# A change to a kernel

A Trainium2 kernel in raw Bass. Each change is traced through the code before it is run; then its result is given, and at the end why.

## The inputs

From the reference program:

~~~python
kernel_name = 'mk_adj_preln_d1_adj_512_b7adfb'
_drawn_inputs = setup_inputs
def setup_inputs(seed: int = 0):
    np.random.seed(seed)
    _w = jnp.asarray
    def _rec_inputs():
        import jax
        import jax.numpy as jnp
        _gk = jax.random.key(seed)
        x = -0.0002928 + 1 * jax.random.normal(jax.random.fold_in(_gk, 1), (2708, 512), jnp.float32)
        _a = jax.random.bernoulli(jax.random.fold_in(_gk, 2), 0.0118168, (2708, 2708))
        _a = jnp.logical_or(_a, jnp.swapaxes(_a, -1, -2))
        _a = jnp.logical_or(_a, jnp.eye(2708, dtype=bool))
        _af = _a.astype(jnp.float32)
        _af = _af * jax.random.uniform(jax.random.fold_in(_gk, 3), (2708, 2708), jnp.float32, 0.05, 1)
        adj = _af
        return x, adj
    x, adj = _rec_inputs()
    def _L0_gnn_setup():
        import jax, jax.numpy as jnp
        import numpy as np
        N, NFEAT, NHID = (8192, 512, 1024)
        def _gc(x, adj, W, b):
            return adj @ (x @ W) + b
        key = jax.random.key(seed)
        ks = jax.random.split(key, 8)
        def glorot(k, shape):
            bound = 1.0 / np.sqrt(shape[0])
            return jax.random.uniform(k, shape, jnp.float32, -bound, bound)
        return {'x': jax.random.normal(ks[0], (N, NFEAT), jnp.float32), 'adj': jax.random.uniform(ks[1], (N, N), jnp.float32), 'W1': glorot(ks[2], (NFEAT, NHID)), 'b1': glorot(ks[3], (NHID,)), 'W2': glorot(ks[4], (NHID, NHID)), 'b2': glorot(ks[5], (NHID,)), 'W3': glorot(ks[6], (NHID, NFEAT)), 'b3': glorot(ks[7], (NFEAT,))}
    _L0_gnn_all = _L0_gnn_setup()
    _L0_gnn_in = {k: v for k, v in _L0_gnn_all.items() if k in ('W1', 'b1', 'W2', 'b2', 'W3', 'b3', )}
    del _L0_gnn_all
    return {
        "x": x,
        "adj": adj,
        "L0_gnn_W1": _L0_gnn_in["W1"],
        "L0_gnn_b1": _L0_gnn_in["b1"],
        "L0_gnn_W2": _L0_gnn_in["W2"],
        "L0_gnn_b2": _L0_gnn_in["b2"],
        "L0_gnn_W3": _L0_gnn_in["W3"],
        "L0_gnn_b3": _L0_gnn_in["b3"],
    }
def setup_inputs(seed=0):
    import zlib
    import numpy as np
    out = dict(_drawn_inputs(seed))
    spreads = {}
    factors = {'L0_gnn_b1': 29.652, 'L0_gnn_b2': 200.0, 'L0_gnn_b3': 200.0}
    for name, (base, spread) in spreads.items():
        noise = np.random.default_rng([zlib.crc32(name.encode()), seed]).standard_normal(out[name].shape)
        drawn = base * np.exp(spread * noise) if base else spread * noise
        out[name] = jnp.asarray(drawn.astype(out[name].dtype))
    for name, factor in factors.items():
        out[name] = (out[name] * factor).astype(out[name].dtype)
    return out
~~~

## The kernel

This version passes the check below. Parts that the changes do not touch are left out, as marked.

~~~python
from contextlib import ExitStack
import concourse.bass as bass
from concourse import mybir
F32 = mybir.dt.float32
F32R = mybir.dt.float32r
ALU = mybir.AluOpType
ACT = mybir.ActivationFunctionType
P = 128
BANK = 512
EPS = 1e-5
STEP = 32
PAIRS = 10
FULL = 21
SHORT = 21
REST = 74
TAIL = 2 * REST - P
EXTRA = PAIRS
ORDER = (1, 2, 3, 4, 5, 6, 0, 7, 8, 9)
EARLY = 8
BLOCKS1 = [b for t in ORDER for b in (t, t + PAIRS)] + [20, SHORT]
BLOCKS = [b for t in ORDER[:EARLY] + (EXTRA,) + ORDER[EARLY:] for b in ((20, 21) if t == EXTRA else (t, t + PAIRS))]
# ... lines 22 to 28 stand in the diff
HALF = sum(WIDTH)
STRIDE = 1360
DIRECT = {0: (0, 0), 1: (1, 0), 6: (1, 1)}
X11, X12, S2, S3, S1, X22, S4 = range(7)
H1_PLACE = {S2: 0, S3: 1, S4: 2, S1: 3, X22: 4}
HOLD = {S2: 3, S3: 2, S1: 1, X22: 0}
EXTRA_PLACE = {X11: 0, X12: 2, X22: 3, S2: 4, S3: 5, S4: 6, S1: 7}
W2_PLACE = {X11: 0, X12: 1, S3: 2, S1: 3, X22: 4, S2: 5, S4: 6}
# ... lines 37 to 42 left out
PAIR_BUFS = 3
LATE_BLOCKS = (3, 5)
LAG = 5
def pair_of(block):
    return EXTRA if block >= 2 * PAIRS else block % PAIRS
def first_node(block):
    return block * P
def block_runs(block):
    first = first_node(block)
# ... lines 52 to 54 left out
        self.kind, self.cut = kind, cut
# ... lines 56 to 58 left out
        self.block = self.part = self.pair = self.chunk = self.half = self.k = None
# ... lines 60 to 62 left out
        self.phase, self.chunk, self.part, self.banks = phase, chunk, part, banks
        self.tiles, self.tail, self.left = [], None, None
        self.extra = None
        self.block = None
        self.done = []
        self.before = []
        self.free_drained = self.free_copied = None
class Plan:
    def __init__(self):
        self.steps, self.groups = [], []
        self.cuts = self.lows = self.slots = self.tails = 0
        self.raws, self.first_raw = 1, 1
        self.raw_user = [None] * (RAW + 1)
        self.done = self.drained = self.copied = self.stat = self.relu = self.comb = self.final = 0
# ... lines 77 to 80 left out
        self.stored, self.owed = {}, set()
# ... lines 82 to 86 left out
    def later(self, cuts, emit):
        at = self.cuts + cuts
        self.pending.append((at, emit))
        self.pending.sort(key=lambda q: q[0])
    def tile(self, kind, ring, loads=1, low=True):
# ... lines 92 to 108 left out
        before = self.raw_user[j.raw]
# ... lines 110 to 124 left out
        assert buf not in self.owed
# ... lines 126 to 134 left out
        self.stored[buf] = self.stored.get(buf, 0) + 16
# ... lines 136 to 153 left out
def columns_chunk(block):
    first = first_node(block)
# ... lines 156 to 159 left out
        self.kind, self.cut, self.ready = kind, cut, cut + 1
# ... lines 161 to 165 left out
def plan_pass1():
    tiles, steps, raws, used = [], [], 0, 0
# ... lines 168 to 177 left out
        before = raw_user[j.raw % RAW1]
# ... lines 179 to 188 left out
        q.block, q.q = block, len(xs)
# ... lines 190 to 192 left out
    for c in range(CHUNKS):
        mine = []
        for n, b in enumerate(BLOCKS1[:-1]):
            second = take_x(b) if c == 0 and n == 1 else None
            j = tile("adj")
            j.chunk, j.block, j.n = c, b, n
            first = c == 0 and n == 0
# ... lines 200 to 232 left out
            if c == 1 and n % 2 == 1 and 2 < n < 18:
# ... lines 234 to 236 left out
                steps.append(("cut", w))
            if c > 0 and n == 0:
                steps.append(("drain", c - 1))
        by_chunk.append(mine)
    steps.append(("drain", CHUNKS - 1))
    assert sum(j.kind == "weight" for j in tiles) == 8
    return tiles, steps, by_chunk, tails, xs
def plan_main():
    p = Plan()
    p.done = 8 * CHUNKS
    p.drained = p.copied = 4 * CHUNKS
    at = {"rotation": 1, "stage": 0, "tail_freed": [p.done, p.done]}
    def spread_in(extra):
        if extra:
            extra.pop(0)()
    def tail_step(g, c):
# ... lines 253 to 258 stand in the diff
                b = g.block
                p.drained += 2
                g.free_drained = p.drained
                turn, side = divmod(j, 2)
                p.relu += 1
# ... lines 264 to 269 stand in the diff
                elif side == 0:
                    p.stationary("h1", b, X11, turn, side)
                else:
                    p.stationary("h1", b - PAIRS, X12, turn, side)
                    p.comb += 4
                    p.steps.append(("combine", ("h1", b - PAIRS, turn, p.stat, p.comb - 4)))
            return go
        for j, b in enumerate(BLOCKS):
            g = p.group("h1", None, None, [(2 * j) % 8, (2 * j + 1) % 8])
            g.block = b
            t = p.tile("h1", True, len(block_runs(b)))
# ... lines 281 to 284 left out
            p.later({20: LATE_BLOCKS[0], 21: LATE_BLOCKS[1]}.get(j, lag), emit(g, j))
    def pass2():
# ... lines 287 to 293 left out
        def load_extra(part):
            first = p.tile("extra2", False)
            second = p.tile("extra2", False, low=False)
# ... lines 297 to 300 left out
        for part in range(7):
            if part == 0:
                extra = [lambda: None] * 2 + [lambda: load_extra(X11)] + [lambda: None] * 4 + [lambda: load_extra(X12)]
            elif part < 6:
                extra = [lambda i=part + 1: load_extra(i)] + [lambda t=t, i=part + 1: load_h1(i, t) for t in ORDER]
            else:
                extra = [lambda q=q, i=i: load_w2(i, q) for i in (X11, X12, S2) for q in range(4)]
            for c in range(CHUNKS):
                first = 4 * (at["rotation"] % 2)
# ... lines 310 to 330 left out
                p.later(LAG, lambda g=g: drain2(g))
            assert not extra
        at["pass2_end"] = last_of["end", 6]
    def drain2(g):
        part, c = g.part, g.chunk
        p.count_drains(g, range(4), 2 if part == 4 else 1)
        bufs = busy = None
        if part in (1, 4):
# ... lines 339 to 345 left out
        p.steps.append(("drain", (g, bufs, busy, p.drained)))
        if bufs:
            number = p.drained
# ... lines 349 to 357 left out
    def w2_phase():
# ... lines 359 to 365 left out
        for c in range(CHUNKS):
            for part in range(7):
                first = 4 * (at["rotation"] % 2)
                at["rotation"] += 1
                g = p.group("w2", c, part, [first + m for m in range(4)])
                extra = []
                if c == 0 and part in ahead:
                    extra = [lambda q=q, i=ahead[part]: load_w2(i, q) for q in range(4)]
                if c == 2 and part > 2:
                    extra = [lambda k=k: load_w3(k) for k in (12 - 2 * part, 13 - 2 * part)]
# ... lines 376 to 386 left out
                p.later(4, lambda g=g: drain_w2(g, (0, 1)))
                p.later(7, lambda g=g: drain_w2(g, (2, 3)))
    def drain_w2(g, ms):
        part = g.part
# ... lines 391 to 398 left out
        p.steps.append(("drain", (g, ms, busy, spare)))
        if part == 1:
            at["paced", g.chunk] = p.drained
        if finals:
            number = p.drained
            p.owed |= set(finals)
            def relu():
# ... lines 406 to 415 left out
    def w3_phase(lag):
# ... lines 417 to 426 left out
        def combined(pair, bufs):
            combine(pair, bufs)
            for part, which, row in ((S1, 1, 1), (S3, 0, 1), (S2, 0, 0), (S4, 1, 0)):
                p.stationary("w3", pair, part, bufs[which], row)
        def emit(g, j):
            def go():
                b = g.block
                if EARLY <= pair_of(b) < PAIRS:
                    buf = ("stash", 2 * (b % PAIRS - EARLY) + b // PAIRS)
                else:
                    buf = ("pair", j % 3)
                reuse = None
                if buf[0] == "pair" and j >= 3:
                    reuse = p.stat_of["w3", pair_of(BLOCKS[j - 3]), S4]
                p.copied += 1
                p.ready_of["w3", b] = p.copied
                g.free_copied = p.copied
                p.steps.append(("block", (g, buf, reuse)))
                while carry:
# ... lines 446 to 452 stand in the diff
                    p.comb += 4
                    n = p.comb - 4
                    carry.append(lambda: p.steps.append(("combine", ("w3", EXTRA, bufs, None, n))))
                elif PAIRS <= b < PAIRS + EARLY:
# ... lines 457 to 459 left out
                elif b == BLOCKS[-1]:
                    a, z = [(("stash", 2 * q), ("stash", 2 * q + 1)) for q in (0, 1)]
                    for part, which, row in ((X11, 0, 0), (X12, 1, 0), (X22, 1, 1)):
                        for pair, bufs in ((8, a), (9, z)):
                            late.append(lambda part=part, which=which, row=row, pair=pair, bufs=bufs:
                                        p.stationary("w3", pair, part, bufs[which], row))
# ... lines 466 to 478 left out
        for j, b in enumerate(BLOCKS):
# ... lines 480 to 482 left out
                t = p.tile("w3", True, len(block_runs(b)))
# ... lines 484 to 488 left out
            p.later(due - p.cuts, emit(g, j))
        return late
    def pass3(late):
        at["rotation"] = 2
        p.first_raw = 0
        ends, w3_end = [], p.groups[-1].done[-1]
        for c in range(CHUNKS):
            for part in range(7):
# ... lines 497 to 499 left out
                for i, t in enumerate(ORDER):
                    j = p.tile("moving", True)
                    j.chunk, j.part, j.pair = c, part, t
                    g.tiles.append(j)
                    p.release(j, g, False)
                    if i == 0:
# ... lines 506 to 512 stand in the diff
                        k.place_freed = ("group", ends[n - 2] if n > 1 else w3_end)
                        g.extra = k
                k = p.tile("left", True, low=False)
# ... lines 516 to 518 left out
                ends.append(g.done[-1])
                at["tail_freed"][g.tail[0] % 2] = g.done[-1]
                p.emit_due()
                p.later(LAG, lambda g=g: drain3(g))
        assert not late
    def drain3(g):
        part = g.part
# ... lines 526 to 529 left out
        p.steps.append(("drain", (g, busy)))
        for where, half, side, last in {1: [(4, 0, 0, 1)],
# ... lines 532 to 534 left out
            p.steps.append(("finish", (g.chunk, where, half, side, g.free_drained)))
        if finals:
            number = g.free_drained
# ... lines 538 to 550 left out
def gcn_kernel(nc, x, xT, adjT, adjX, W1, W2, W3, b1, b2T, b3T, outT, TS, TX, P1, P2, HS, HX, W2S, H2, HX3):
    N, F = x.shape
    H = W1.shape[1]
    KF, KH = F // P, H // P
    REP = P
# ... lines 556 to 559 left out
    steps = plan.steps
# ... lines 561 to 591 left out
    S = place("S", [P, PAIRS, 7, 2, QUARTER], F32R, 0)
# ... lines 593 to 599 left out
    ring = place("ring", [P, RING, 2, BANK], F32R, ring_at)
# ... lines 601 to 607 left out
    pair_buf = place("pair_buf", [P, PAIR_BUFS, 2, H], F32, z)
# ... lines 609 to 640 left out
    with ExitStack() as ctx:
        def sem(name):
            return ctx.enter_context(nc.semaphore(name))
# ... lines 644 to 677 left out
        drained = sem("drained")
        copied = sem("copied")
        first_half_in = sem("first_half_in")
        relu_done = sem("relu_done")
# ... lines 682 to 688 stand in the diff
        kept_stored = [sem(f"kept_stored{i}") for i in range(PAIR_BUFS)]
        sums_stored = [sem(f"sums_stored{i}") for i in range(PAIR_BUFS)]
        e_stored = [sem(f"e_stored{i}") for i in range(8)]
        g_stored = [sem(f"g_stored{i}") for i in range(4)]
# ... lines 693 to 698 left out
        block = ctx.enter_context(nc.Block())
        def stored_sem(buf):
            return {"e": e_stored, "g": g_stored, "u": u_stored, "v": v_stored}[buf[0]][buf[1]]
        def buffer(buf):
            kind, i = buf
            return {"pair": pair3, "stash": stash}[kind][:, i, :]
        def x_tile(q):
            return (rep[0:REP, :], slice(0, REP)) if q.block == SHORT else (xin[:, q.block, 1, :], slice(0, P))
        def x_column(n, which):
            rows = slice(0, REP if xs1[n].block == SHORT else P)
# ... lines 709 to 732 left out
        def held_count(j):
            first = 8 * CHUNKS + 4 * KF + j.chunk * 4 * KF + (0 if j.part in (S2, S3) else 2 * KF)
            return first + 2 * j.pair + (1 if j.part in (S3, S1) else 2)
        def stationary(a):
            phase, pair, part = a[0:3]
            if phase == "h1":
                turn, side = a[3:5]
                src = pair_buf[:, turn % PAIR_BUFS, side, :]
                out = h1_stat(part)
                return out[:, pair, 0, :], out[:, pair, 1, :], src[:, 0:F]
            src = buffer(a[3])
# ... lines 744 to 746 left out
        first_cuts = [a for kind, a in steps[:2] if kind == "cut"]
        w3_stats = plan.stat_of["w3", 9, S4]
        w3_early = plan.stat_of["w3", 7, S4]
        h1_groups = [g for g in groups if g.phase == "h1"]
        w3_groups = [g for g in groups if g.phase == "w3"]
        pass3_groups = [g for g in groups if g.phase == "pass3"]
        extra_turn = BLOCKS.index(20) // 2
# ... lines 754 to 760 stand in the diff
        def store_stacked(engine, first, second, tile, stored):
            engine.dma_start(first, tile).then_inc(stored, 16)
# ... lines 763 to 788 stand in the diff
                    for i in range(2)]
        def wait_cut(engine, j):
            if j.low is None:
                engine.wait_ge(hi_done, j.cut + 1)
            else:
                engine.wait_ge(lo_done, j.low)
        @block.sync
        def _(sp):
            def load_x(q):
                b = q.block
                if b == SHORT:
                    sp.wait_ge(warmed, 3)
                    for r in range(3):
                        sp.dma_start(rep[r * STEP:r * STEP + TAIL, :], x[b * P:N, :]).then_inc(rep_in, 16)
# ... lines 803 to 854 left out
            sp.dma_start(b3_cols[:, :], b3T).then_inc(cols_in, 16)
            sp.wait_ge(lo1_done, tails1[0].ready)
            sp.dma_start(b1_rows[:, :], b1.partition_broadcast(P)).then_inc(b1_in, 16)
            while stores < made_total:
# ... lines 859 to 865 stand in the diff
                    sp.wait_ge(kept_stored[i], kept(i, PAIRS + 1))
                    sp.wait_ge(sums_stored[i], sums(i))
            def extra_rows(part, c, row):
                if part in DIRECT:
                    k, a = DIRECT[part]
                    return adjX[k, row, :, columns(a, c)]
                i = {S2: 3, S3: 1, S1: 0, X22: 2}[part]
                if ("tx", c) not in seen:
                    seen["tx", c] = 1
                    for k in (0, 2):
                        sp.wait_ge(prep_out[k], 32 * (c + 1))
                return TX[row, i, :, within(c)]
            def load(j):
# ... lines 879 to 883 left out
                elif r == 0:
                    sp.wait_ge(g_stored[0], plan.stored["g", 0])
                elif r >= RAW - 1:
                    sp.wait_ge(stage_stored[r - RAW - 1 + STAGES], 16 * CHUNKS)
                if j.kind == "h1":
# ... lines 889 to 893 left out
                    for at_, first, w in block_runs(j.block):
                        sp.dma_start(raw[:, r, :].rearrange("p (k i) -> p k i", k=KF)[:, :, at_:at_ + w],
                                     P1[:, :, first:first + w].rearrange("k p i -> p k i")).then_inc(raw_in[r], 16)
                elif j.kind == "w3":
                    need = columns_chunk(j.block)
                    if need > seen["h2"]:
                        for buf, value in at["h2", need].items():
                            sp.wait_ge(stored_sem(buf), value)
                        seen["h2"] = need
                    for at_, first, w in block_runs(j.block):
                        sp.dma_start(raw[:, r, :].rearrange("p (k i) -> p k i", k=KF)[:, :, at_:at_ + w],
                                     H2[j.half * KF:(j.half + 1) * KF, :, first:first + w]
# ... lines 906 to 911 left out
                elif j.kind == "moving":
                    if "made" not in seen:
                        seen["made"] = 1
                        for i in range(2):
                            sp.wait_ge(made_stored[i], 16 * made_total // 2)
                    sp.dma_start(raw[:, r, 0:WIDTH[j.chunk]], TS[j.pair, :, j.part - 2, within(j.chunk)]) \
                        .then_inc(raw_in[r], 16)
# ... lines 919 to 936 stand in the diff
                        wait_h1()
                    sp.dma_start(raw[:, r, :], HS[j.pair, H1_PLACE[j.part], :, :]).then_inc(raw_in[r], 16)
                elif j.kind == "w2s":
                    where = {X11: (0, 0), X12: (1, 0), X22: (1, 1)}.get(j.part)
                    if where:
                        k = j.pair + where[0] * KF
                        src = W2[k * P:(k + 1) * P, where[1] * F:(where[1] + 1) * F]
# ... lines 944 to 950 left out
                elif j.kind == "p2":
                    k, a = DIRECT[j.part]
                    if ("p2", j.chunk) not in seen:
                        seen["p2", j.chunk] = 1
                        for buf, value in at["p2", j.chunk].items():
                            sp.wait_ge(stored_sem(buf), value)
                    sp.dma_start(raw[:, r, 0:WIDTH[j.chunk]], P2[k * KF + j.pair, :, columns(a, j.chunk)]) \
                        .then_inc(raw_in[r], 16)
# ... lines 959 to 964 stand in the diff
                        sp.wait_ge(tail_lo, n - 1)
                    else:
                        sp.wait_ge(lo1_done, tails1[-1].cut + 1)
# ... lines 968 to 973 left out
            for i in range(8):
                sp.wait_ge(e_stored[i], plan.stored["e", i])
        @block.scalar
        def _(act):
# ... lines 978 to 982 left out
            def centre(n):
                tile, rows = x_tile(xs1[n])
                act.activation(tile, tile, ACT.Relu, bias=x_column(n, "-mean")).then_inc(centred, 1)
            def cut1(j):
                w = WIDTH[j.chunk] if j.chunk is not None else None
                if j.kind == "x":
# ... lines 989 to 991 left out
                    tile, rows = x_tile(j)
# ... lines 993 to 1031 left out
            def cut(j):
# ... lines 1033 to 1053 left out
                if j.kind == "w3w":
                    part = [k for k, i in HOLD.items() if i == j.k // 2][0]
                    for q in (2 * (j.k % 2), 2 * (j.k % 2) + 1):
                        act.wait_ge(lo_done, at["held", 2, part, q].low)
                        if part == S2:
                            act.wait_ge(prep_done, held_count(at["held", 2, X22, q]))
# ... lines 1060 to 1063 left out
            for kind, j in steps1:
# ... lines 1065 to 1071 left out
                for m in range(KF):
                    for a in range(2):
                        i = 8 * c + 2 * m + a
                        s = i % STAGES
                        if a == 0:
# ... lines 1077 to 1079 left out
                            act.copy(stage(s)[:, 0:WIDTH[c]], ps[:, 2 * m, 0:WIDTH[c]]).then_inc(copied, 1)
                            act.wait_ge(copied, 4 * c + m + 1)
# ... lines 1082 to 1085 left out
            for kind, a in steps:
# ... lines 1087 to 1089 left out
                elif kind == "tail":
# ... lines 1091 to 1093 left out
                    if a.phase == "pass3":
                        act.wait_ge(g_stored[1], plan.stored["g", 1])
# ... lines 1096 to 1098 left out
                elif kind == "block" and a[0].phase == "h1":
                    g, turn, side, number, n = a
                    tile = pair_buf[:, turn % PAIR_BUFS, side, :]
                    if g.block == SHORT:
# ... lines 1103 to 1116 stand in the diff
                elif kind == "block":
                    g, buf, reuse = a
                    if g is w3_groups[0]:
                        for i in range(8):
                            act.wait_ge(e_stored[i], at["h2", CHUNKS - 1]["e", i])
                    if reuse:
                        act.wait_ge(stat_lo, reuse)
                    if g.block == SHORT:
                        act.wait_ge(joined, 6)
                        act.copy(buffer(buf)[0:STEP], spill_1[0:STEP, :]).then_inc(copied, 1)
# ... lines 1127 to 1137 stand in the diff
                        b = pair + PAIRS if part == X12 and pair < PAIRS else pair
                        act.wait_ge(relu_done, plan.ready_of["h1", b])
                    else:
                        if pair >= EARLY and part == X11:
                            act.wait_ge(group_done, w3_groups[-1].done[-1])
                        if part in (S1, S2, S3, S4) and pair < PAIRS:
                            act.wait_ge(combined, plan.comb_of["w3", pair, part])
                        else:
                            b = pair + PAIRS if part in (X12, X22) and pair < PAIRS else pair
                            act.wait_ge(copied, plan.ready_of["w3", b])
                    hi, lo, src = stationary(a)
                    act.copy(hi, src).then_inc(stat_hi, 1)
                elif kind == "drain" and a[0].part == 0:
                    g = a[0]
                    c = g.chunk
                    if g.phase == "pass2":
                        for m in range(KF):
                            act.wait_ge(group_done, g.done[m])
                            act.copy(U[:, m, within(c)], ps[:, g.banks[m], 0:WIDTH[c]]).then_inc(copied, 1)
                        continue
                    ms, busy = a[1:3] if g.phase == "w2" else ((0, 1), a[1])
# ... lines 1159 to 1165 stand in the diff
                            act.wait_ge(e_stored[x + m], busy[i])
                        act.wait_ge(group_done, g.done[m])
                        act.copy(e(x + m, c), ps[:, g.banks[m], 0:WIDTH[c]]).then_inc(copied, 1)
                elif kind == "relu":
                    g, ms, finals, number, n = a
                    act.wait_ge(drained, number)
                    act.wait_ge(cols_in, 32)
                    for m, (which, i) in zip(ms, finals):
                        k = m if g.part in (1, 6) else KF + m
                        tile = e(i, g.chunk) if which == "e" else spill(i, g.chunk)
                        act.activation(tile, tile, ACT.Relu, bias=b2_cols[:, k:k + 1]).then_inc(relu_done, 1)
                elif kind == "store" and a[0].phase == "pass2":
                    g, bufs, number = a
                    c = g.chunk
                    half = 0 if g.part in (1, 5) else 1
                    side = 0 if g.part in (1, 6) else 1
                    act.wait_ge(drained, number)
                    for m, buf in enumerate(bufs):
                        src = {"e": e(buf[1], c), "u": U[:, m, within(c)], "v": V[:, m, within(c)]}[buf[0]]
                        act.dma_start(P2[side * KF + m, :, columns(half, c)], src).then_inc(stored_sem(buf), 16)
                elif kind == "store" and a[0].phase == "w2":
                    g, ms, finals, n = a
                    half = 0 if g.part in (1, 5) else 1
                    act.wait_ge(relu_done, n)
                    for m, (which, i) in zip(ms, finals):
                        k = m if g.part in (1, 6) else KF + m
                        tile = e(i, g.chunk) if which == "e" else spill(i, g.chunk)
                        act.dma_start(H2[k, :, nodes(half, g.chunk)], tile).then_inc(stored_sem((which, i)), 16)
                elif kind == "store":
                    g, finals, number = a
                    half = 0 if g.part in (1, 5) else 1
                    side = 0 if g.part in (1, 6) else 1
                    if g.part in (1, 4):
                        act.wait_ge(finished, plan.final_of[g.chunk, g.part])
                    else:
                        act.wait_ge(drained, number)
# ... lines 1202 to 1208 left out
        def _(dve):
            dve.memset(rep[:, :], 0.0).then_inc(rep_zeroed, 1)
            dve.memset(raw_tail[:, :, :], 0.0).then_inc(zeroed, 1)
            def statistics(n):
                tile, rows = x_tile(xs1[n])
# ... lines 1214 to 1217 left out
                half = 6 * (n % 2)
                dve.bn_stats(stats[rows, half:half + 6], tile).then_inc(stats_done, 1)
                dve.wait_ge(stats_done, n + 1)
                dve.bn_aggr(moments[rows, 2 * n:2 * n + 2], stats[rows, half:half + 6]).then_inc(moments_done, 1)
# ... lines 1222 to 1238 left out
            def cut1(j):
# ... lines 1240 to 1258 left out
                if j.kind == "x":
                    n = j.q
                    dve.wait_ge(newton_done, 3 * (n + 1))
                    if j.block == SHORT:
                        rows = slice(STEP, STEP + TAIL)
# ... lines 1264 to 1276 left out
                elif j.kind == "tail":
                    rows = slice(2 * STEP, REP)
                    dve.tensor_tensor(slot_tail1[rows, :, 0:w], raw_tail[rows, :, 0:w],
                                      slot_tail1[rows, :, 0:w].bitcast(F32), ALU.subtract).then_inc(lo1_done, 1)
# ... lines 1281 to 1322 left out
            for kind, a in steps:
# ... lines 1324 to 1326 left out
                elif kind == "tail":
# ... lines 1328 to 1330 left out
                    rows = slice(0, LOW)
                    dve.tensor_tensor(slot_tail[rows, 0:WIDTH[c]], raw_tail[rows, 0, 0:WIDTH[c]],
                                      slot_tail[rows, 0:WIDTH[c]].bitcast(F32), ALU.subtract).then_inc(tail_lo, 1)
                elif kind == "block" and a[0].phase == "h1":
                    g, turn, side, number, n = a
# ... lines 1336 to 1340 left out
                    if turn >= PAIR_BUFS and side == 0:
                        dve.wait_ge(sums_stored[i], 32 * (turn // PAIR_BUFS))
                    for half in range(2):
                        cols = slice(half * F, (half + 1) * F)
                        dve.wait_ge(group_done, g.done[half])
                        if g.block == SHORT:
                            out = pair_buf[0:STEP, i, side, cols]
                            if half:
                                dve.wait_ge(drained, number - 1)
                            dve.tensor_copy(spill_1[0:STEP, :], ps[STEP:2 * STEP, g.banks[half], :]).then_inc(joined, 1)
                            dve.tensor_tensor(out, ps[0:STEP, g.banks[half], :], b1_rows[0:STEP, cols], ALU.add) \
                                .then_inc(joined, 1)
                            dve.wait_ge(joined, 2 * half + 2)
# ... lines 1354 to 1357 left out
                elif kind == "block":
                    g = a[0]
                    if g.block == SHORT:
                        low = spill_1[0:STEP, :]
                        dve.wait_ge(g_stored[1], plan.stored["g", 1])
# ... lines 1363 to 1370 left out
                elif kind == "drain" and a[0].part != 0 and a[0].phase == "pass2":
                    g, bufs, busy, number = a
# ... lines 1373 to 1376 left out
                    for m in range(KF):
# ... lines 1378 to 1381 left out
                        if part == 1 or part == 2:
                            dve.wait_ge(copied, plan.copied_of["pass2", c, m])
# ... lines 1384 to 1397 left out
                elif kind == "drain" and a[0].part != 0:
# ... lines 1399 to 1407 left out
                    for i, m in enumerate(ms):
# ... lines 1409 to 1416 left out
                        side = 0 if part in (1, 6) else 1
# ... lines 1418 to 1425 left out
                        if part == 1:
                            dve.wait_ge(copied, plan.copied_of[g.phase, g.chunk, m])
                        else:
                            dve.wait_ge(drained, plan.chain_before[g.phase, g.chunk, m, part])
# ... lines 1430 to 1455 left out
        def _(pool):
# ... lines 1457 to 1477 left out
            for i in range(made_total):
                make(i)
            def combine1(pair, turn, stat, n):
# ... lines 1481 to 1490 stand in the diff
                if stat is not None:
                    pool.wait_ge(stat_lo, stat - 1)
                pool.tensor_tensor(a2, a1, a2, ALU.subtract).then_inc(combined, 1)
# ... lines 1494 to 1499 left out
                if pair == EXTRA:
                    store_stacked(pool, *(HX[4:6, k].rearrange("s p f -> p s f") for k in range(2)),
# ... lines 1502 to 1506 left out
                if pair == EXTRA:
                    store_stacked(pool, *(HX[6:8, k].rearrange("s p f -> p s f") for k in range(2)),
                                  B.rearrange("p (s f) -> p s f", s=2), sums_stored[i])
                else:
                    pool.dma_start(HS[pair, 2:4, :, :].rearrange("s p f -> p s f"),
                                   B.rearrange("p (s f) -> p s f", s=2)).then_inc(sums_stored[i], 16)
            def combine3(pair, bufs, stat, n):
# ... lines 1514 to 1522 stand in the diff
                pool.tensor_tensor(z2, a2, z2, ALU.add).then_inc(combined, 1)
                pool.wait_ge(combined, n + 1)
                pool.tensor_tensor(a2, a1, a2, ALU.subtract).then_inc(combined, 1)
# ... lines 1526 to 1529 left out
                if pair == EXTRA:
                    store_stacked(pool, *stacks3(S2, 2), A.rearrange("p (s f) -> p s f", s=2), sums3_stored)
                    pool.wait_ge(combined, n + 4)
                    store_stacked(pool, *stacks3(S4, 2), B.rearrange("p (s f) -> p s f", s=2), sums3_stored)
# ... lines 1534 to 1591 left out
            def held_sums(c, second, q, operands):
                w = WIDTH[c]
                y11, y12, more, turn, number = operands
# ... lines 1595 to 1601 left out
                pool.wait_ge(prep_in[turn], number[0])
                if second:
                    pool.tensor_tensor(one, y12, y11, ALU.subtract).then_inc(prep_done, 1)
                    pool.wait_ge(prep_in[2 + turn], number[1])
                    pool.tensor_tensor(two, more, hold[:, HOLD[S2], q, 0:w], ALU.subtract).then_inc(prep_done, 1)
                else:
                    pool.wait_ge(prep_in[2 + turn], number[1])
# ... lines 1609 to 1611 left out
            def prep_held(c):
                ahead = None
                for n in range(2 * KF):
                    second, q = divmod(n, KF)
# ... lines 1616 to 1620 left out
                    mine = ahead or held_load(c, second, q, 0 if alone else n % 2)
# ... lines 1622 to 1639 left out
            for c in range(CHUNKS):
                for buf, value in at["p2", c].items():
                    pool.wait_ge(stored_sem(buf), value)
# ... lines 1643 to 1651 left out
            turn = 0
            for kind, a in steps:
                if kind != "finish":
                    continue
                c, where, half, side, number = a
                for m in range(2):
                    i = turn % 4
                    k = 2 * side + m
                    if turn >= 4:
                        pool.wait_ge(finished, turn - 3)
# ... lines 1662 to 1666 left out
                pool.wait_ge(drained, number)
# ... lines 1668 to 1673 left out
        def _(pe):
# ... lines 1675 to 1681 left out
            for c in range(CHUNKS):
                w = WIDTH[c]
                for j in chunks1[c]:
# ... lines 1685 to 1691 left out
                    for m, a in order:
# ... lines 1693 to 1701 left out
                        if j.n == 0 and c > 0:
                            if a == 0:
                                pe.wait_ge(copied, 4 * (c - 1) + m + 1)
# ... lines 1705 to 1713 left out
            def bank_free(g, i):
                before = g.before[i]
                if before is None:
                    m = g.banks[i] // 2
                    pe.wait_ge(copied, 4 * (CHUNKS - 1) + m + 1)
                    pe.wait_ge(drained, 4 * (CHUNKS - 1) + m + 1)
                    return
                if before.free_copied is not None:
                    pe.wait_ge(copied, before.free_copied)
                if before.free_drained is not None:
                    pe.wait_ge(drained, before.free_drained)
            def block_group(g):
                if g is h1_groups[0]:
                    pe.wait_ge(lo1_done, max(j.ready for j in tiles1 if j.kind == "weight"))
                if g is w3_groups[0]:
                    pe.wait_ge(lo_done, max(j.low for k, j in steps if k == "cut" and j.kind == "w3w"))
# ... lines 1730 to 1762 left out
            def pass2_group(g):
                w = WIDTH[g.chunk]
                part = h1_stat(g.part)
                for n, j in enumerate(g.tiles):
                    if g.chunk == 0 and g.part in (X11, X12):
                        pe.wait_ge(stat_lo, plan.stat_of["h1", j.pair, g.part])
# ... lines 1769 to 1777 left out
                wait_cut(pe, g.extra[0])
                wait_cut(pe, g.extra[1])
# ... lines 1780 to 1796 left out
            def pass3_group(g):
                w = WIDTH[g.chunk]
                for n, j in enumerate(g.tiles):
                    if g.chunk == 0:
                        pe.wait_ge(stat_lo, plan.stat_of["w3", j.pair, j.part])
# ... lines 1802 to 1810 left out
                wait_cut(pe, g.extra)
# ... lines 1812 to 1821 left out
def kernel(**inputs):
# ... lines 1823 to 1830 left out
    H = W1.shape[1]
    def halves(a):
        return np.pad(a.reshape(len(a), 2, HALF), ((0, 0), (0, 0), (0, STRIDE - HALF))).reshape(len(a), 2 * STRIDE)
    def stacks(a):
        second = np.zeros((P, a.shape[1]), a.dtype)
# ... lines 1836 to 1855 left out
    more = [nc.dram_tensor(k, shape, F32, kind="Internal").ap() for k, shape in scratch.items()]
# ... lines 1857 to 1860 left out
~~~

## The check

Each version is built for the chip and then run in the instruction-level simulator with its race detector on. The run must end, and the outputs must be finite and agree with the reference within bounds. A version can fail by a data race, a semaphore race, a deadlock, NaN or inf, wrong values, a read of memory that it has not written, or a refusal by the build. The simulator fills memory that was never written with NaN and refuses most reads of bytes that still belong to an earlier tile.

## Change 1, to the kernel above

~~~diff
--- before.py
+++ after.py
@@ -22,7 +22,7 @@
 AGAIN = P - REST
 MOST = P // 2
 LOW = P - P // 4
-KEPT = 18
+KEPT = 9 * 16
 WIDTH = (512, 512, 330)
 START = (0, 512, 1024)
 CHUNKS = 3
@@ -253,6 +253,10 @@
         p.tails += 1
         g.tail = (p.tails, c, at["tail_freed"][p.tails % 2])
         p.steps.append(("tail", g))
+    def lay(phase, b, buf, number):
+        for third in range(1 if b == SHORT else 3):
+            for k, cuts in ((0, third), (1, 6 + third)):
+                p.later(cuts, lambda k=k, third=third: p.steps.append(("lay", (phase, b, buf, k, third, number))))
     def h1_phase(lag):
         def emit(g, j):
             def go():
@@ -264,6 +268,7 @@
                 p.ready_of["h1", b] = p.relu
                 p.steps.append(("block", (g, turn, side, p.drained, p.relu)))
                 if pair_of(b) == EXTRA:
+                    lay("h1", b, (turn, side), p.relu)
                     if side == 1:
                         p.comb += 4
                         p.steps.append(("combine", ("h1", EXTRA, turn, None, p.comb - 4)))
@@ -446,7 +451,7 @@
                     carry.pop(0)()
                 bufs = (("pair", (j - 1) % 3), ("pair", j % 3))
                 if pair_of(b) == EXTRA:
-                    p.steps.append(("keep", (b, buf, p.copied)))
+                    lay("w3", b, buf, p.copied)
                 if b == 20:
                     return
                 if b == SHORT:
@@ -506,7 +511,7 @@
                         tail_step(g, c)
                     spread_in(late)
                     p.emit_due()
-                    if i == 2:
+                    if i == (2 if ends else 5):
                         k = p.tile("extra3", False)
                         n = 7 * c + part
                         k.part, k.pair = part, n % 2
@@ -682,7 +687,7 @@
         stat_hi = sem("stat_hi")
         stat_lo = sem("stat_lo")
         combined = sem("combined")
-        kept3_stored = sem("kept3_stored")
+        set_stored = {(s, k): sem(f"{s}_set_stored{k}") for s in ("h1", "w3") for k in range(2)}
         extra_in = sem("extra_in")
         joined = sem("joined")
         sums3_stored = sem("sums3_stored")
@@ -754,7 +759,7 @@
         prepared = 8 * CHUNKS + 4 * KF + 4 * KF * CHUNKS
         def kept(i, turns):
             mine = [t for t in range(turns) if t % PAIR_BUFS == i]
-            return 16 * (len(mine) + (KEPT - 1) * (extra_turn in mine))
+            return 16 * (len(mine) - (extra_turn in mine))
         def sums(i):
             mine = [t for t in range(PAIRS + 1) if t % PAIR_BUFS == i]
             return 32 * (len(mine) + 3 * (extra_turn in mine))
@@ -763,26 +768,42 @@
             engine.dma_start(second[0:MOST], tile[0:MOST]).then_inc(stored, 16)
             for row in (MOST, LOW):
                 engine.dma_start(second[row:row + P // 4], tile[REST - P // 4:REST]).then_inc(stored, 16)
-        def store_full(engine, where, tile, stored):
-            for k in range(2):
-                rows = tile[k * MOST:(k + 1) * MOST]
-                first, second = where(k, 0), where(k, 1)
+        def store_full(engine, phase, k, third, tile):
+            first, second = (set_rows(phase, k, stack) for stack in range(2))
+            stored = set_stored[phase, k]
+            rows = tile[k * MOST:(k + 1) * MOST]
+            if third == 0:
                 engine.dma_start(first[0:MOST], rows).then_inc(stored, 16)
                 engine.dma_start(first[REST:REST + STEP], rows[0:STEP]).then_inc(stored, 16)
+            elif third == 1:
                 engine.dma_start(first[REST + STEP:P], rows[STEP:AGAIN]).then_inc(stored, 16)
                 engine.dma_start(second[0:MOST], rows).then_inc(stored, 16)
+            else:
                 for row in (MOST, LOW):
                     engine.dma_start(second[row:row + MOST + STEP - REST], rows[REST - STEP:MOST]).then_inc(stored, 16)
-        def store_short(engine, where, tile, stored):
-            for k in range(2):
-                rows = tile[k * TAIL // 2:(k + 1) * TAIL // 2]
-                engine.dma_start(where(k, 0)[MOST:REST], rows).then_inc(stored, 16)
-                for row in (LOW, P):
-                    engine.dma_start(where(k, 1)[row + MOST - REST:row], rows).then_inc(stored, 16)
-        def kept1(k, stack):
-            return HX[2 * k:2 * k + 2, stack].rearrange("s p f -> p s f")
-        def kept3(k, stack):
+        def store_short(engine, phase, k, tile):
+            stored = set_stored[phase, k]
+            rows = tile[k * TAIL // 2:(k + 1) * TAIL // 2]
+            engine.dma_start(set_rows(phase, k, 0)[MOST:REST], rows).then_inc(stored, 16)
+            for row in (LOW, P):
+                engine.dma_start(set_rows(phase, k, 1)[row + MOST - REST:row], rows).then_inc(stored, 16)
+        def set_rows(phase, k, stack):
+            if phase == "h1":
+                return HX[2 * k:2 * k + 2, stack].rearrange("s p f -> p s f")
             return HX3[2 * k:2 * k + 2, :, stack * QUARTER:(stack + 1) * QUARTER].rearrange("s p f -> p s f")
+        def lay(engine, phase, b, buf, k, third, number):
+            if phase == "h1":
+                turn, side = buf
+                tile = pair_buf[:, turn % PAIR_BUFS, side, :]
+                engine.wait_ge(relu_done, number)
+            else:
+                tile = buffer(buf)
+                engine.wait_ge(copied, number)
+            tile = tile.rearrange("p (s f) -> p s f", s=2)
+            if b == SHORT:
+                store_short(engine, phase, k, tile)
+            else:
+                store_full(engine, phase, k, third, tile)
         def stacks3(part, n):
             where = EXTRA_PLACE[part]
             return [HX3[where:where + n, :, i * QUARTER:(i + 1) * QUARTER].rearrange("s p f -> p s f")
@@ -859,7 +880,6 @@
                 store_made(stores)
                 stores += 1
             seen = {"p1": 0, "h2": -1}
-            waited = []
             def wait_h1():
                 seen["h1"] = 1
                 for i in range(PAIR_BUFS):
@@ -919,18 +939,17 @@
                 elif j.kind == "left":
                     sp.dma_start(raw[:, r, 0:WIDTH[j.chunk]], extra_rows(j.part, j.chunk, 0)).then_inc(raw_in[r], 16)
                 elif j.kind == "extra2":
-                    if "extra" not in seen:
-                        seen["extra"] = 1
-                        i = extra_turn % PAIR_BUFS
-                        sp.wait_ge(kept_stored[i], kept(i, extra_turn + 1))
+                    if j.part in (X11, X12) and j.half == 0:
+                        sp.wait_ge(set_stored["h1", j.part], KEPT)
                     if j.part > 1 and "h1" not in seen:
                         wait_h1()
                     sp.dma_start(raw[:, r, :], HX[EXTRA_PLACE[j.part], j.half, :, :]).then_inc(raw_in[r], 16)
                 elif j.kind == "extra3":
-                    which, value = (kept3_stored, 16 * KEPT) if j.part in (X11, X12, X22) else (sums3_stored, 128)
-                    if which not in waited:
-                        waited.append(which)
-                        sp.wait_ge(which, value)
+                    if j.part in (X11, X12):
+                        sp.wait_ge(set_stored["w3", j.part], KEPT)
+                    elif j.part != X22 and "sums3" not in seen:
+                        seen["sums3"] = 1
+                        sp.wait_ge(sums3_stored, 128)
                     sp.dma_start(raw[:, r, :], HX3[EXTRA_PLACE[j.part], :, :]).then_inc(raw_in[r], 16)
                 elif j.kind == "s":
                     if "h1" not in seen:
@@ -959,6 +978,8 @@
             for kind, a in steps:
                 if kind == "cut":
                     load(a)
+                elif kind == "lay" and a[3] == 1:
+                    lay(sp, *a)
                 elif kind == "tail":
                     n, c, _ = a.tail
                     if n > 1:
@@ -1103,14 +1124,7 @@
                         tile = tile[0:STEP]
                     act.wait_ge(drained, number)
                     act.activation(tile, tile, ACT.Relu).then_inc(relu_done, 1)
-                    stored = kept_stored[turn % PAIR_BUFS]
-                    if g.block == 20:
-                        act.wait_ge(relu_done, n)
-                        store_full(act, kept1, tile.rearrange("p (s f) -> p s f", s=2), stored)
-                    elif g.block == SHORT:
-                        act.wait_ge(relu_done, n)
-                        store_short(act, kept1, tile.rearrange("p (s f) -> p s f", s=2), stored)
-                    elif side == 1:
+                    if side == 1 and pair_of(g.block) != EXTRA:
                         act.wait_ge(relu_done, n)
                         act.dma_start(HS[g.block - PAIRS, H1_PLACE[X22], :, :], tile[:, F:H]) \
                             .then_inc(kept_stored[turn % PAIR_BUFS], 16)
@@ -1127,11 +1141,8 @@
                         continue
                     act.wait_ge(group_done, g.done[0])
                     act.copy(buffer(buf), ps[:, g.banks[0], :]).then_inc(copied, 1)
-                elif kind == "keep":
-                    b, buf, n = a
-                    tile = buffer(buf).rearrange("p (s f) -> p s f", s=2)
-                    act.wait_ge(copied, n)
-                    (store_short if b == SHORT else store_full)(act, kept3, tile, kept3_stored)
+                elif kind == "lay" and a[3] == 0:
+                    lay(act, *a)
                 elif kind == "stat":
                     phase, pair, part = a[0:3]
                     if phase == "h1":
@@ -1159,7 +1170,8 @@
                     x = sides(c)[0] if g.phase == "w2" else 0
                     if g is pass3_groups[0]:
                         act.wait_ge(stat_lo, w3_early)
-                        act.wait_ge(kept3_stored, 16 * KEPT)
+                        for k in range(2):
+                            act.wait_ge(set_stored["w3", k], KEPT)
                         act.wait_ge(sums3_stored, 128)
                     for i, m in enumerate(ms):
                         if busy[i]:
@@ -1481,10 +1493,13 @@
                 i = turn % PAIR_BUFS
                 A, B = pair_buf[:, i, 0, :], pair_buf[:, i, 1, :]
                 a1, a2, z1, z2 = A[:, 0:F], A[:, F:H], B[:, 0:F], B[:, F:H]
-                pool.wait_ge(kept_stored[i], kept(i, turn + 1))
-                if pair == EXTRA:
+                if pair != EXTRA:
+                    pool.wait_ge(kept_stored[i], kept(i, turn + 1))
+                else:
+                    for k in range(2):
+                        pool.wait_ge(set_stored["h1", k], KEPT)
                     for k, tile in enumerate((A, B)):
-                        pool.dma_start(tile.rearrange("p (s f) -> p s f", s=2), kept1(k, 0)).then_inc(extra_in, 16)
+                        pool.dma_start(tile.rearrange("p (s f) -> p s f", s=2), set_rows("h1", k, 0)).then_inc(extra_in, 16)
                     pool.wait_ge(extra_in, 32)
                 pool.tensor_tensor(z2, a2, z2, ALU.add).then_inc(combined, 1)
                 pool.wait_ge(combined, n + 1)
@@ -1514,9 +1529,10 @@
                 A, B = (buffer(b) for b in bufs)
                 a1, a2, z1, z2 = A[:, 0:QUARTER], A[:, QUARTER:F], B[:, 0:QUARTER], B[:, QUARTER:F]
                 if pair == EXTRA:
-                    pool.wait_ge(kept3_stored, 16 * KEPT)
+                    for k in range(2):
+                        pool.wait_ge(set_stored["w3", k], KEPT)
                     for k, tile in enumerate((A, B)):
-                        pool.dma_start(tile.rearrange("p (s f) -> p s f", s=2), kept3(k, 0)).then_inc(extra_in, 16)
+                        pool.dma_start(tile.rearrange("p (s f) -> p s f", s=2), set_rows("w3", k, 0)).then_inc(extra_in, 16)
                     pool.wait_ge(extra_in, 64)
                 else:
                     pool.wait_ge(stat_lo, stat)
~~~

### Trace

1. Hunks in order.
 - `KEPT` goes from 18 to 144.
 - A plan helper `lay` queues steps `(phase, b, buf, k, third, number)`.
 - The h1 and w3 blocks 20 and 21 call it; "keep" goes away.
 - The first extra3 tile moves from `i == 2` to `i == 5`.
 - `kept3_stored` becomes four semaphores `set_stored[phase, k]`.
 - `kept()` drops the extra turn.
 - `store_full` and `store_short` are split by k and third, writing HX and HX3 through `set_rows`.
 - The SP waits of extra2 and extra3 change, and SP issues the k=1 lays.
 - ACT loses its inline stores and issues the k=0 lays; its pass3 wait changes.
 - Pool's combine1 and combine3 wait on `set_stored`.

2. Semaphore totals. For one k, block 20 gives thirds 0, 1 and 2 with 2 DMAs each, so 6. Block 21 calls `store_short` once per k: one DMA to `first` and two to `second`, so 3. That is 9 x 16 = 144 = `KEPT`. The helper emits `range(1 if b == SHORT else 3)`, so the short block is not stored three times. Every wait on these semaphores asks for the full 144, so no partial count of several DMAs can satisfy one. All k=0 increments come from ACT-issued DMAs and all k=1 from SP-issued ones. The totals match.

3. `kept()`. `BLOCKS.index(20)` is 16, so `extra_turn` = 8, in buffer 2. Turns of buffer 2 are 2, 5 and 8. ACT's remaining store needs `side == 1 and pair_of(g.block) != EXTRA`, so turns 2 and 5 give 32. `kept(2, 11)` = 16 * (3 - 1) = 32. For turn 9 in buffer 0, turns 0, 3, 6 and 9 give 64, equal to four stores. For turn 5, `kept(2, 6)` = 32. Combine1 for turn 8 no longer waits on `kept_stored[2]`; the stores of turns 2 and 5 were already awaited by Pool at turn 5. This closes.

4. Written rows. With MOST 64, REST 74, STEP 32, AGAIN 54, LOW 96, `first` gets 0:64, 74:106, 106:128 from block 20 and 64:74 from block 21. `second` gets 0:64, 64:86, 96:118 and then 86:96, 118:128. The pieces are disjoint and cover 128, so the unordered DMAs cannot race with each other and no row stays unwritten. Source lengths: `rows[32:54]` is 22 against 106:128; `rows[42:64]` is 22 against 64:86. The short rows are 0:10 and 10:20, inside the STEP rows that the relu writes, although the tile is now unsliced.

5. Sources ready? In h1 `number` is `p.relu` taken after this block's increment, and `engine.wait_ge(relu_done, number)` stands in front of every piece on either engine. In w3 it is `p.copied` after the block's increment, and the copy of the buffer increments `copied`. The k=1 pieces on SP have the same wait. Could the delay of up to 8 cuts let something overwrite the source? In h1, turns 9 and 10 use buffers 0 and 1, while turn 8 is in buffer 2. The next writer is Pool's reload, behind both `set_stored["h1", k]` waits. In w3, blocks 20 and 21 are j = 16 and 17, buffers ("pair", 1) and ("pair", 2); j = 18 to 21 are pairs 8 and 9 and go to the stash. Pool's reload again waits for both totals, and the first pass3 drain by ACT waits for both as well as for 128 of `sums3_stored`. No overwrite is open.

6. Does SP wait for something it itself issues later? The extra2 tile of X12 waits on `set_stored["h1", 1]`, fed only by SP. Let block 21's tile be cut c. Its block is emitted at c + lag, its k=1 lay at c + lag + 6. Four h1 tiles follow, so pass2 begins near c + 5. `extra` puts X11 at the third entry, whose two tiles take cuts, and X12 at the eighth, near c + 27. With lag 5 the lay is at c + 11. Block 20's last k=1 piece is one block earlier plus 8, near c + 12. Both precede c + 27. The h1 lag value is not printed; only one well above the printed lags (`LAG` 5, `LATE_BLOCKS` 3 and 5) would upset this.

7. X11's extra2 load waits on ACT's k=0 pieces: c + 5 for block 21 and c + 6 for block 20's third at the same lag, against about c + 12. ACT reaches them through cuts whose loads SP issued earlier. `wait_h1` asks for `sums_stored[2]`, which needs Pool's extra combine and so SP's own lay; it first occurs in part 1, a whole group after the lays.

8. The lay waits on SP. SP stops for `relu_done` six cuts after the block step, when the tiles that block's groups need are already issued. DVE's turn 9 and 10 blocks need `sums_stored` of buffers 0 and 1, not of the extra turn, so Pool standing in the extra combine holds up neither. No cycle results.

9. w3 and pass3. Each w3 block takes half tiles, so at least eight cuts lie between block 21 and pass3. Part 0's extra at `i == 5` waits only on ACT's set 0. Part 1's extra comes in the next group, well after SP's k=1 pieces at +6 to +8. The ACT wait before draining group 0 is five cuts past that group's end, also later than the lays. PE uses `g.extra` after the group's ten moving tiles, so `i == 5` still precedes its use.

10. Coverage by part. X11 is place 0 (set 0), X12 place 2 and X22 place 3 (set 1). X22 is part 5, loaded by SP after its own X12 wait. S2 is the first sum part and waits for 128; `store_stacked` gives 4 x 16 twice. In extra2 only `j.half == 0` waits; the half assignment is not printed, but `first` and `second` are issued in order. X22 and the sums follow X12 and `wait_h1`.

11. Builder matters. `later(0, ...)` is called while a pending entry runs; the body of `emit_due` is not printed. Three net semaphores are added and their total cannot be formed; the Trainium skill's overview gives 256 per core. DMAs from SP and ACT between SBUF and DRAM are legal forms.

12. Weighing. Counts, row coverage, source lifetimes and step order all close. The riskiest new access is SP's X12 load of HX behind its own k=1 stores, closed by `sp.wait_ge(set_stored["h1", j.part], KEPT)` with the lays earlier in the step list. The remaining doubt is the unprinted lag and pending loop. The forecast is that the version passes.

Verdict before the run: it passes the check (chance of passing: 84 in 100).

### Result

The version passed the check. It also gave the right result on a Trainium2 chip.

## Why change 1 passed

A near version failed with a data race:

~~~text
RaceCondition: Single-core race (core 0)
WRITE(pair_buf_75) without proper synchronization with prior op READ(pair_buf_75) that updates h1_set_stored1 to 64, but this WRITE only waited on h1_set_stored1 >= 0. Both are SDMA packets (numbered per (queue, engine) ring, over the whole run, in the order their producers registered them): prior is packets on HWDGE queue of SP (qSPDynamicHW) engines 0,1,2,3,4,5,6,7,8,9,10,11,12,13,14,15 (#168 on engine 0); current is packets on SWDGE queue 0 (qPoolDynamic) engines 0,1,2,3,4,5,6,7,8,9,10,11,12,13,14,15 (#16 on engine 0): different DMA queues, and nothing but a waited semaphore orders packets  [cut]
[cut]
~~~

From that version to this one:

~~~diff
--- before.py
+++ after.py
@@ -1497,6 +1497,7 @@
                     pool.wait_ge(kept_stored[i], kept(i, turn + 1))
                 else:
+                    for k in range(2):
+                        pool.wait_ge(set_stored["h1", k], KEPT)
                     for k, tile in enumerate((A, B)):
-                        pool.wait_ge(set_stored["h1", k], KEPT)
                         pool.dma_start(tile.rearrange("p (s f) -> p s f", s=2), set_rows("h1", k, 0)).then_inc(extra_in, 16)
                     pool.wait_ge(extra_in, 32)
@@ -1529,6 +1530,7 @@
                 a1, a2, z1, z2 = A[:, 0:QUARTER], A[:, QUARTER:F], B[:, 0:QUARTER], B[:, QUARTER:F]
                 if pair == EXTRA:
+                    for k in range(2):
+                        pool.wait_ge(set_stored["w3", k], KEPT)
                     for k, tile in enumerate((A, B)):
-                        pool.wait_ge(set_stored["w3", k], KEPT)
                         pool.dma_start(tile.rearrange("p (s f) -> p s f", s=2), set_rows("w3", k, 0)).then_inc(extra_in, 16)
                     pool.wait_ge(extra_in, 64)
~~~

The riskiest place is Pool's reload of `A` and `B` for the extra turn. Each set k holds rows `tile[k * MOST:(k + 1) * MOST]` of block 20, which is `A`, and rows `tile[k * TAIL // 2:(k + 1) * TAIL // 2]` of block 21, which is `B`. So SP's k=1 pieces still read `A` (block 20's upper 64 rows) and `B`, while ACT's k=0 pieces read the lower ones. The reload writes all 128 partitions of `A` from set 0 and all of `B` from set 1.

This version waits for `set_stored["h1", k]` at `KEPT` for both k before either reload. `KEPT` is 144: six DMAs for block 20 and three for block 21. Full counts mean every piece has finished reading and landed.

The near version put each wait inside the reload loop, so the write of `A` followed only the set 0 wait. Its message says just that: the write on Pool's queue had waited on `h1_set_stored1 >= 0`, while the prior SP read of `pair_buf_75` raises that semaphore to 64. The message names no source lines; likely this is the reload of `A`.

The deciding rule comes from the message and the Trainium skill's DMA page: different queues are not ordered, and only a waited completion semaphore orders them. The w3 reload moved its waits the same way; the printed part of the message does not reach it, so a race there is not run.

The trace in hindsight. The forecast was right. Step 5 decided it: the reload stands behind both `set_stored["h1", k]` waits, and behind both totals in w3. It did not spell out that set 1's pieces also read `A`, which is why one wait is too few. Steps 2 and 4 supply the exact 144 and the row ranges; both recount correctly. 

Step 6 rested on the unprinted h1 lag, step 10 on the unprinted half assignment and step 11 on the unprinted body of `emit_due`. The pass settles that none of these broke this build and schedule.

To carry over. When stores out of a buffer are split over several queues and semaphores, check that whoever overwrites the buffer first waits, itself or through an engine that has waited, for every semaphore whose DMAs read it, not only the one for the data being loaded.
